# A change to a kernel

A Trainium2 kernel in Tile for eight cores. Each change is traced through the code before it is run; then its result is given, and at the end why.

## The inputs

From the reference program:

~~~python
kernel_name = 'mk_metaformer_d1_conv_nchw96_r2_35d614'
~~~

The reference program's inputs, by name, type and shape, before any split over the cores:

~~~text
x: bfloat16 [4, 48, 128, 128]
L0_conv_w_pc: bfloat16 [12, 12, 3, 3]
L0_conv_w_in: bfloat16 [254, 48, 1, 1]
L0_conv_fft_w: bfloat16 [254, 1, 1, 8, 5]
L0_conv_w_out: bfloat16 [48, 127, 1, 1]
L0_ffn_W1: bfloat16 [192, 48]
L0_ffn_b1: bfloat16 [192]
L0_ffn_W2: bfloat16 [48, 192]
L0_ffn_b2: bfloat16 [48]
~~~

## The kernel

This version passes the check below. Lines that stand in the diff are not repeated here, as marked.

~~~python
import numpy as np
import concourse.bass as bass
from concourse import mybir
from concourse.libnrt import PhysicalAddress, logical_to_physical_core_id
from concourse.replica_groups import get_dma_mask_from_physical
ACT = mybir.ActivationFunctionType
ALU = mybir.AluOpType
AX = mybir.AxisListType
F32, F16, BF16, U16 = mybir.dt.float32, mybir.dt.float16, mybir.dt.bfloat16, mybir.dt.uint16
NODE = 128
MAGIC = float(2**31)
GS = 16.0
def input_shard_spec():
    return {"x": (("core_a", "core_b"), None, None, None)}
def _basis():
    n = np.arange(8)
    B, idx, seen = [], [], set()
    for k1 in range(8):
        for k2 in range(8):
            if (k1, k2) in seen:
                continue
            m = ((-k1) % 8, (-k2) % 8)
            seen |= {(k1, k2), m}
            ph = 2 * np.pi * (k1 * n[:, None] + k2 * n[None, :]) / 8
            kk = (k1, k2) if k2 <= 4 else m
            c, s = np.cos(ph).ravel(), np.sin(ph).ravel()
            B.append(c / np.linalg.norm(c))
            idx.append(kk)
            if m != (k1, k2):
                B.append(s / np.linalg.norm(s))
                idx.append(kk)
    return np.array(B), idx
def _constants():
    B, idx = _basis()
    F = np.zeros((8, 2, 8, 2, 64))
    for p in range(2):
        F[:, p, :, p, :] = B.T.reshape(8, 8, 64)
    F = F.reshape(128, 128)
    G = F.T * GS
    sel = np.zeros((128, 128))
    for f, (a, b) in enumerate(idx):
        for p in range(2):
            if b in (0, 4):
                sel[a * 5 + b, p * 64 + f] += 0.5 / GS
                sel[((-a) % 8) * 5 + b, p * 64 + f] += 0.5 / GS
            else:
                sel[a * 5 + b, p * 64 + f] += 1.0 / GS
    C = 48 * np.eye(48) - 1
    Cm = np.zeros((128, 96))
# ... lines 50 to 58 stand in the diff
    V, S, P, T = nc.vector, nc.scalar, nc.gpsimd, nc.tensor
    cdata = _constants()
    cdram = nc.inline_tensor(cdata, name="kconst")
    mk = np.zeros((2, 128, 2), np.float32)
# ... lines 63 to 74 stand in the diff
                              mybir.DependencyInfo(mybir.DependencyClass.NoSync, mybir.DependencyReason.DATA),
                              reason="accumulation groups of one bank in turn")
        pid = nc.sync.partition_id()
# ... lines 78 to 398 stand in the diff
~~~

## The check

Each version is built for the chip and then run in the instruction-level simulator with its race detector on. The run must end, and the outputs must be finite and agree with the reference within bounds. A version can fail by a data race, a semaphore race, a deadlock, NaN or inf, wrong values, a read of memory that it has not written, or a refusal by the build. The simulator fills memory that was never written with NaN and refuses most reads of bytes that still belong to an earlier tile. Tile gives a tile its slot at its first write; tiles of one tag take their slots in the order in which the code first writes them, while other ready work may be reordered; a deadlock over slots is found when the kernel is built.

## Change 1, to the kernel above

~~~diff
--- before.py
+++ after.py
@@ -50,9 +50,12 @@
     Cm[0:48, 0:48] = C
     Cm[64:112, 48:96] = C
     msk = np.zeros((128, 8))
-    for p in range(96):
-        msk[p, p // 12] = 1
-    return np.concatenate([np.eye(128), F, G, sel, Cm, msk], axis=1).astype(np.float16)
+    ex = np.zeros((128, 128))
+    for e in range(2):
+        for k in range(48):
+            msk[e * 64 + k, e * 4 + k // 12] = 1
+            ex[k % 12, e * 64 + k] = 1
+    return np.concatenate([Cm, np.eye(128), ex, msk, F, G, sel], axis=1).astype(np.float16)
 def kernel(tc, ins, outs):
     nc = tc.nc
     x, out = ins["x"], outs[0]
@@ -63,12 +66,13 @@
     mk[1, 112:, 0] = 1.0
     mk[0, :16, 1] = 1.0
     mdram = nc.inline_tensor(mk, name="kmask")
+    zdram = nc.inline_tensor(np.zeros((16, 2048), np.float32), name="kzero")
     with (
         tc.sbuf_pool(name="persist", bufs=1) as pp,
         tc.sbuf_pool(name="work", bufs=2) as wp,
         tc.psum_pool(name="ps", bufs=1) as ps,
     ):
-        def bank(tag, bufs):
+        def bank():
             return ps.tile([128, 512], F32, name="bank", tag="bank", bufs=8)
         def after(later, earlier):
             tc.add_manual_dep(later.ins, earlier.ins.name,
@@ -78,321 +82,349 @@
         half = nc.sync.snap(pid % 2)
         xr = pp.tile([128, 4, 8, 8, 16], BF16, name="xr")
         xs = pp.tile([128, 4, 8, 8, 16], BF16, name="xs")
-        xh = pp.tile([128, 8, 8, 16], BF16, name="xh")
+        xh = pp.tile([48, 8, 8, 16], BF16, name="xh")
         masks = pp.tile([128, 2], F32, name="masks")
-        V.memset(xh[0:48], 0.0)
-        zdram = nc.inline_tensor(np.zeros((16, 2048), np.float32), name="kzero")
+        cs = pp.tile([128, cdata.shape[1]], F16, name="cs")
+        V.memset(xh[:], 0.0)
+        NC1 = 96 + 128 + 128 + 8
+        nc.scalar.dma_start(out=cs[:, 0:NC1], in_=cdram[:, 0:NC1])
         for p in (48, 112):
             nc.scalar.dma_start(out=xr[p:p + 16].rearrange("p q r w c -> p (q r w c)").bitcast(F32), in_=zdram[:, :])
-        cs = pp.tile([128, cdata.shape[1]], F16, name="cs")
-        nc.scalar.dma_start(out=cs[:], in_=cdram[:, :])
-        for q in range(4):
+        xv = x[0, :, bass.ds(half * 64, 64), :].rearrange("c (q s r) w -> c q s (r w)", q=4, s=2)
+        for q0, q1 in ((0, 1), (1, 2), (2, 4)):
             for s in range(2):
-                nc.sync.dma_start(
-                    out=xr[s * 64:s * 64 + 48, q],
-                    in_=x[0, :, bass.ds(half * 64 + (s * 32 + q * 8), 8), :].rearrange("c r (w k) -> c r w k", k=16),
-                )
+                nc.sync.dma_start(out=xr[s * 64:s * 64 + 48, q0:q1].rearrange("p q r w c -> p q (r w c)"),
+                                  in_=xv[:, q0:q1, s])
         for r in (0, 7):
-            nc.sync.dma_start(out=xh[0:48, :, r, :],
+            nc.sync.dma_start(out=xh[:, :, r, :],
                               in_=x[0, :, bass.ds(64 - half, 1), :].rearrange("c r (w k) -> c (r w) k", k=16))
         nc.sync.dma_start(out=masks[:], in_=mdram[bass.ds(half, 1), :, :].rearrange("o p k -> (o p) k"))
-        o = 0
-        I = cs[:, 0:128]
-        Fm = cs[:, 128:256]
-        Gm = cs[:, 256:384]
-        Sel = cs[:, 384:512]
-        Cm = cs[:, 512:608]
-        Msk = cs[:, 608:616]
-        wi = pp.tile([128, 2, 2, 64], BF16, name="wi")
+        Cm, I, Ex, Msk = cs[:, 0:96], cs[:, 96:224], cs[:, 224:352], cs[:, 352:360]
+        Fm, Gm, Sel = cs[:, 360:488], cs[:, 488:616], cs[:, 616:744]
+        wi = pp.tile([128, 2, 48], BF16, name="wi")
         fw = pp.tile([128, 2, 40], BF16, name="fw")
         wo = pp.tile([48, 128], BF16, name="wo")
-        w1a = pp.tile([128, 2, 64], BF16, name="w1a")
-        w1c = pp.tile([64, 2, 64], BF16, name="w1c")
-        w2 = pp.tile([48, 256], BF16, name="w2")
+        w1a = pp.tile([128, 48], BF16, name="w1a")
+        w1c = pp.tile([64, 48], BF16, name="w1c")
+        w2 = pp.tile([48, 192], BF16, name="w2")
         wpc = pp.tile([12, 12, 9], BF16, name="wpc")
-        bias = pp.tile([128, 3], BF16, name="bias")
-        for t in (wi, wo, w1a, w1c):
-            P.memset(t[:], 0.0)
-        V.memset(bias[:], 0.0)
+        b1r = pp.tile([1, 192], BF16, name="b1r")
+        b2r = pp.tile([1, 48], BF16, name="b2r")
+        P.memset(wo[:, 96:128], 0.0)
         w_in, fft, w_out = ins["L0_conv_w_in"], ins["L0_conv_fft_w"], ins["L0_conv_w_out"]
         W1, b1, W2, b2 = ins["L0_ffn_W1"], ins["L0_ffn_b1"], ins["L0_ffn_W2"], ins["L0_ffn_b2"]
         w_in2 = w_in[:, :, :, :].rearrange("o c a b -> o (c a b)")
         fft2 = fft[:, :, :, :, :].rearrange("o a b r c -> o (a b r c)")
         nc.scalar.dma_start(out=wpc[:], in_=ins["L0_conv_w_pc"][:, :, :, :].rearrange("o i a b -> o i (a b)"))
+        nc.scalar.dma_start(out=cs[:, NC1:], in_=cdram[:, NC1:])
         for h in range(2):
-            nc.scalar.dma_start(out=wi[:, h, 0, 0:48], in_=w_in2[126 * h:126 * h + 128, :])
-            nc.scalar.dma_start(out=wi[:, h, 1, 0:48], in_=w_in2[126 * h:126 * h + 128, :])
-            nc.scalar.dma_start(out=fw[:, h, :], in_=fft2[126 * h:126 * h + 128, :])
+            nc.gpsimd.dma_start(out=wi[:, h, :], in_=w_in2[126 * h:126 * h + 128, :])
+            nc.gpsimd.dma_start(out=fw[:, h, :], in_=fft2[126 * h:126 * h + 128, :])
         nc.scalar.dma_start(out=wo[:, 0:127], in_=w_out[:, :, :, :].rearrange("o c a b -> o (c a b)"))
-        for d in range(2):
-            nc.sync.dma_start(out=w1a[:, d, 0:48], in_=W1[0:128, :])
-            nc.sync.dma_start(out=w1c[:, d, 0:48], in_=W1[128:192, :])
-            nc.sync.dma_start(out=bias[d * 64:d * 64 + 64, 1:2], in_=b1[128:192].rearrange("(p o) -> p o", o=1))
-            nc.sync.dma_start(out=bias[d * 64:d * 64 + 48, 2:3], in_=b2[0:48].rearrange("(p o) -> p o", o=1))
-        nc.sync.dma_start(out=bias[:, 0:1], in_=b1[0:128].rearrange("(p o) -> p o", o=1))
-        nc.sync.dma_start(out=w2[:, 0:192], in_=W2[:, :])
-        nc.sync.dma_start(out=w2[:, 192:256], in_=W2[:, 128:192])
+        nc.scalar.dma_start(out=w1a[:], in_=W1[0:128, :])
+        nc.scalar.dma_start(out=w1c[:], in_=W1[128:192, :])
+        nc.scalar.dma_start(out=w2[:], in_=W2[:, :])
+        nc.scalar.dma_start(out=b1r[:], in_=b1[:].rearrange("(o p) -> o p", o=1))
+        nc.scalar.dma_start(out=b2r[:], in_=b2[:].rearrange("(o p) -> o p", o=1))
         def quant(dst, src):
             V.tensor_scalar(out=dst.bitcast(U16), in0=src.bitcast(U16), scalar1=MAGIC, scalar2=MAGIC,
                             op0=ALU.add, op1=ALU.subtract)
-        wblk = pp.tile([96, 9, 8, 12], F16, name="wblk")
-        wpx = pp.tile([12, 9, 8, 12], BF16, name="wpx")
-        V.tensor_copy(out=wpx[:], in_=wpc[:].rearrange("o i t -> o t i").unsqueeze(2).to_broadcast([12, 9, 8, 12]))
-        wp_ps = bank("m", 2)
-        for t in range(9):
-            T.matmul(wp_ps[0:96, t * 12:(t + 1) * 12],
-                     lhsT=wpx[:, t].rearrange("o g i -> o (g i)"),
-                     rhs=I[0:12, 0:12], start=True, stop=True)
-        V.tensor_tensor(
-            out=wblk[:],
-            in0=wp_ps[0:96, 0:108].rearrange("p (t o) -> p t o", o=12).unsqueeze(2).to_broadcast([96, 9, 8, 12]),
-            in1=Msk[0:96, :].unsqueeze(1).unsqueeze(3).to_broadcast([96, 9, 8, 12]), op=ALU.mult)
+        xt = pp.tile([128, 4, 8, 2, 64], F16, name="xt")
+        xt12 = pp.tile([128, 960], F16, name="xt12")
+        P.memset(xt[:, :, :, :, 48:64], 0.0)
+        x12 = xt12[:].rearrange("p (w g c) -> p w g c", w=8, g=10)
+        ss = pp.tile([128, 80], F32, name="ss1")
+        rst = pp.tile([128, 80], F32, name="rst1")
+        neghalf = pp.tile([128, 16], F32, name="neghalf")
+        eps1 = pp.tile([128, 1], F32, name="eps1")
+        dummy = pp.tile([128, 2], F32, name="dummy")
+        V.memset(eps1[:], 2304.0e-6)
+        V.memset(neghalf[:], -0.5)
+        S.activation(out=dummy[:, 0:1], in_=eps1[:], func=ACT.Sqrt)
+        def rstd1(k):
+            S.activation(out=rst[:, k], in_=ss[:, k], func=ACT.Sqrt, bias=eps1[:], scale=1.0 / 48)
+            V.reciprocal(out=rst[:, k], in_=rst[:, k])
+        def ln1(q):
+            V.tensor_copy(out=xs[:, q].rearrange("p w r c -> p r w c"), in_=xr[:, q])
+            dps = []
+            for w0 in (0, 4):
+                dp = bank()
+                dps.append(dp)
+                for j in range(4):
+                    T.matmul(dp[:, j * 96:(j + 1) * 96], lhsT=xs[:, q, w0 + j].rearrange("p r c -> p (r c)"), rhs=Cm,
+                             start=True, stop=True)
+                k0 = q * 16 + w0 * 2
+                sq = wp.tile([128, 384], F32, name="sq", bufs=4)
+                S.activation(out=sq[:], in_=dp[:, 0:384], func=ACT.Square)
+                V.tensor_reduce(out=ss[:, k0:k0 + 8], in_=sq[:].rearrange("p (k c) -> p k c", c=48), axis=AX.X, op=ALU.add)
+            rstd1(slice(q * 16, q * 16 + 16))
+            for w0, dp in zip((0, 4), dps):
+                k0 = q * 16 + w0 * 2
+                d4 = dp[:, 0:384].rearrange("p (w s c) -> p w s c", w=4, s=2)
+                r4 = rst[:, k0:k0 + 8].rearrange("p (w s) -> p w s", s=2).unsqueeze(3)
+                V.tensor_tensor(out=x12[:, w0:w0 + 4, 1 + 2 * q:3 + 2 * q, :], in0=d4[:, :, :, 0:12],
+                                in1=r4.to_broadcast([128, 4, 2, 12]), op=ALU.mult)
+                V.tensor_tensor(out=xt[:, q, w0:w0 + 4, :, 12:48], in0=d4[:, :, :, 12:48],
+                                in1=r4.to_broadcast([128, 4, 2, 36]), op=ALU.mult)
+        def ln1_halo():
+            xhp = bank()
+            for w in range(8):
+                T.matmul(xhp[:, w * 48:(w + 1) * 48], lhsT=xh[:, w].rearrange("p r c -> p (r c)"), rhs=Cm[0:48, 0:48],
+                         start=True, stop=True)
+            sq = wp.tile([128, 384], F32, name="sq", bufs=4)
+            S.activation(out=sq[:], in_=xhp[:, 0:384], func=ACT.Square)
+            V.tensor_reduce(out=ss[:, 64:72], in_=sq[:].rearrange("p (w c) -> p w c", w=8), axis=AX.X, op=ALU.add)
+            rstd1(slice(64, 72))
+            for e in range(2):
+                rm = pp.tile([128, 8], F32, name=f"rm{e}")
+                V.tensor_scalar(out=rm[:], in0=rst[:, 64:72], scalar1=masks[:, e:e + 1], scalar2=None, op0=ALU.mult)
+                V.tensor_tensor(out=x12[:, :, 9 * e, :],
+                                in0=xhp[:, 0:384].rearrange("p (w c) -> p w c", w=8)[:, :, 0:12],
+                                in1=rm[:].unsqueeze(2).to_broadcast([128, 8, 12]), op=ALU.mult)
+        wblk = pp.tile([128, 9, 2, 64], F16, name="wblk")
+        P.memset(wblk[:], 0.0)
+        w12 = pp.tile([12, 9, 12], F16, name="w12")
+        def conv_weights():
+            wa = bank()
+            for t in range(9):
+                T.matmul(wa[0:12, t * 12:(t + 1) * 12], lhsT=wpc[:, :, t], rhs=I[0:12, 0:12], start=True, stop=True)
+            V.tensor_copy(out=w12[:].rearrange("p t o -> p (t o)"), in_=wa[0:12, 0:108])
+            wb = bank()
+            T.matmul(wb[:, 0:108], lhsT=Ex[0:12, :], rhs=w12[:].rearrange("p t o -> p (t o)"), start=True, stop=True)
+            for e in range(2):
+                V.tensor_tensor(
+                    out=wblk[:, :, e, 0:48].rearrange("p t (g o) -> p t g o", g=4),
+                    in0=wb[:, 0:108].rearrange("p (t o) -> p t o", o=12).unsqueeze(2).to_broadcast([128, 9, 4, 12]),
+                    in1=Msk[:, e * 4:e * 4 + 4].unsqueeze(1).unsqueeze(3).to_broadcast([128, 9, 4, 12]), op=ALU.mult)
+        XPs, cvs = [], []
+        for h in range(2):
+            XPs.append(pp.tile([128, 6, 130], F16, name=f"XP{h}"))
+            cvs.append(pp.tile([128, 8, 64], F16, name=f"cv{h}"))
+            P.memset(XPs[h][:], 0.0)
+        def conv(h):
+            XP, cv = XPs[h], cvs[h]
+            for w0 in (0, 4):
+                tp = bank()
+                prev = None
+                for j in range(4):
+                    b = (w0 + j) * 120 + (1 + 4 * h) * 12
+                    for e in range(2):
+                        rows = slice(e * 64, e * 64 + 48)
+                        c0 = j * 96
+                        own = (16, 96, 0, 80) if e == 0 else (0, 80, 48, 128)
+                        halo = (0, 16, -12, 112, 128) if e == 0 else (80, 96, 12, 0, 16)
+                        m = T.matmul(tp[rows, c0 + own[0]:c0 + own[1]], lhsT=xt12[:, b:b + 48],
+                                     rhs=I[:, own[2]:own[3]], start=True, stop=True)
+                        T.matmul(tp[rows, c0 + halo[0]:c0 + halo[1]], lhsT=xt12[:, b + halo[2]:b + halo[2] + 48],
+                                 rhs=I[:, halo[3]:halo[4]], start=True, stop=True)
+                for e in range(2):
+                    rows = slice(e * 64, e * 64 + 48)
+                    S.copy(out=XP[rows, :, 1 + w0 * 16:65 + w0 * 16].rearrange("p r (w c) -> p w r c", c=16),
+                           in_=tp[rows, 0:384].rearrange("p (w r c) -> p w r c", w=4, r=6))
+            cp = bank()
+            for t in range(9):
+                dy, dx = t // 3, t % 3
+                T.matmul(cp[:], lhsT=wblk[:, t].rearrange("p e c -> p (e c)"),
+                         rhs=XP[:, dy:dy + 4, dx:dx + 128], start=t == 0, stop=t == 8)
+            S.copy(out=cv[:].rearrange("p w (r c) -> p r w c", r=4),
+                   in_=cp[:].rearrange("p (r w c) -> p r w c", r=4, w=8))
+            tb = bank()
+            for w in range(8):
+                for e in range(2):
+                    T.matmul(tb[e * 64:e * 64 + 64, w * 48:w * 48 + 48], lhsT=cv[:, w], rhs=I[:, e * 64:e * 64 + 48],
+                             start=True, stop=True)
+            for k in range(2):
+                S.copy(out=xt[:, 2 * h + k, :, :, 0:12],
+                       in_=tb[:, 0:384].rearrange("p (w k s c) -> p k w s c", w=8, k=2, s=2)[:, k])
         WinT = pp.tile([128, 2, 2, 128], F16, name="WinT")
-        P.memset(WinT[:], 0.0)
-        wi_ps = bank("m", 2)
-        for h in range(2):
-            T.matmul(wi_ps[:, h * 128:h * 128 + 127], lhsT=wi[:, h].rearrange("p d c -> p (d c)"),
-                     rhs=I[:, h:h + 127], start=True, stop=True)
-        for d in range(2):
-            S.copy(out=WinT[d * 64:d * 64 + 64, d, :, 0:127],
-                   in_=wi_ps[d * 64:d * 64 + 64, 0:256].rearrange("p (h c) -> p h c", h=2)[:, :, 0:127])
         fwT = pp.tile([40, 2, 128], F16, name="fwT")
-        V.memset(fwT[:], 0.0)
-        fw_ps = bank("m", 2)
-        for h in range(2):
-            T.matmul(fw_ps[0:40, h * 128:h * 128 + 127], lhsT=fw[:, h, :], rhs=I[:, h:h + 127], start=True, stop=True)
-        V.tensor_copy(out=fwT[:, :, 0:127], in_=fw_ps[0:40, 0:256].rearrange("p (h c) -> p h c", h=2)[:, :, 0:127])
         Wf = pp.tile([128, 256], F32, name="Wf")
-        wf_ps = bank("m", 2)
-        T.matmul(wf_ps[:, 0:256], lhsT=Sel[0:40, :], rhs=fwT[:].rearrange("p h c -> p (h c)"), start=True, stop=True)
-        V.tensor_copy(out=Wf[:], in_=wf_ps[:, 0:256])
         woT = pp.tile([128, 2, 128], F16, name="woT")
         cwT = pp.tile([128, 48], F16, name="cwT")
-        P.memset(woT[:], 0.0)
-        wo_ps = bank("m", 2)
-        T.matmul(wo_ps[:, 0:48], lhsT=wo[:, :], rhs=I[0:48, 0:48], start=True, stop=True)
-        T.matmul(wo_ps[:, 64:112], lhsT=wo[:, :], rhs=Cm[0:48, 0:48], start=True, stop=True)
-        S.mul(out=woT[:, 0, 0:48], in_=wo_ps[:, 0:48], mul=GS)
-        S.mul(out=woT[:, 1, 64:112], in_=wo_ps[:, 0:48], mul=GS)
-        S.mul(out=cwT[:], in_=wo_ps[:, 64:112], mul=GS)
         w1r = pp.tile([128, 3, 128], F16, name="w1r")
         W1T = pp.tile([128, 3, 128], F16, name="W1T")
-        P.memset(w1r[:], 0.0)
-        w1_ps = bank("m", 2)
-        T.matmul(w1_ps[:, 0:128], lhsT=w1a[:].rearrange("p d c -> p (d c)"), rhs=I, start=True, stop=True)
-        T.matmul(w1_ps[:, 128:192], lhsT=w1c[:].rearrange("p d c -> p (d c)"), rhs=I[0:64, 0:64], start=True, stop=True)
-        for d in range(2):
-            r = slice(d * 64, d * 64 + 64)
-            V.tensor_copy(out=w1r[r, d, :], in_=w1_ps[r, 0:128])
-            V.tensor_copy(out=w1r[r, 2, d * 64:d * 64 + 64], in_=w1_ps[r, 128:192])
-        quant(W1T[:], w1r[:])
         w2r = pp.tile([128, 3, 128], F16, name="w2r")
         W2T = pp.tile([128, 3, 128], F16, name="W2T")
-        P.memset(w2r[:], 0.0)
-        w2_ps = bank("m", 2)
-        T.matmul(w2_ps[:, 0:48], lhsT=w2[:, 0:128], rhs=I[0:48, 0:48], start=True, stop=True)
-        T.matmul(w2_ps[:, 64:112], lhsT=w2[:, 128:256],
-                 rhs=I[0:48, 0:48], start=True, stop=True)
-        for d in range(2):
-            r = slice(d * 64, d * 64 + 64)
-            V.tensor_copy(out=w2r[:, d, d * 64:d * 64 + 48], in_=w2_ps[:, 0:48])
-            V.tensor_copy(out=w2r[r, 2, d * 64:d * 64 + 48], in_=w2_ps[r, 64:112])
-        quant(W2T[:], w2r[:])
         bq = pp.tile([128, 3], F32, name="bq")
         b16 = pp.tile([128, 3], F16, name="b16")
-        V.tensor_copy(out=b16[:], in_=bias[:])
-        quant(b16[:], b16[:])
-        V.tensor_copy(out=bq[:], in_=b16[:])
-        xt = pp.tile([128, 4, 8, 2, 64], F16, name="xt")
-        xt12 = pp.tile([128, 8 * 10 * 12 + 32], F16, name="xt12")
-        P.memset(xt[:, :, :, :, 48:64], 0.0)
-        P.memset(xt12[:], 0.0)
-        x12 = xt12[:, 0:960].rearrange("p (w g c) -> p w g c", w=8, g=10)
-        sq = pp.tile([128, 4, 8, 96], F32, name="sq1")
-        ss = pp.tile([128, 72], F32, name="ss1")
-        rst = pp.tile([128, 72], F32, name="rst1")
-        neghalf = pp.tile([128, 72], F32, name="neghalf")
-        V.memset(neghalf[:], -0.5)
-        V.memset(ss[:], 1.0)
-        eps1 = pp.tile([128, 1], F32, name="eps1")
-        V.memset(eps1[:], 2304.0e-6)
-        def rstd1(dst, src):
-            S.activation(out=dst, in_=src, func=ACT.Sqrt, bias=eps1[:], scale=1.0 / 48)
-            V.reciprocal(out=dst, in_=dst)
-        def rstd(dst, src, eps, n):
+        for t in (WinT, woT, w1r, w2r, fwT, b16):
+            P.memset(t[:], 0.0)
+        def weights_a():
+            wps = bank()
+            for d in range(2):
+                r = slice(d * 64, d * 64 + 48)
+                for h in range(2):
+                    T.matmul(wps[r, h * 128:h * 128 + 127], lhsT=wi[:, h, :], rhs=I[:, h:h + 127], start=True, stop=True)
+                V.tensor_copy(out=WinT[r, d, :, 0:127],
+                              in_=wps[r, 0:256].rearrange("p (h c) -> p h c", h=2)[:, :, 0:127])
+            fps = bank()
+            for h in range(2):
+                T.matmul(fps[0:40, h * 128:h * 128 + 127], lhsT=fw[:, h, :], rhs=I[:, h:h + 127], start=True, stop=True)
+            V.tensor_copy(out=fwT[:, :, 0:127], in_=fps[0:40, 0:256].rearrange("p (h c) -> p h c", h=2)[:, :, 0:127])
+            fps2 = bank()
+            T.matmul(fps2[:, 0:256], lhsT=Sel[0:40, :], rhs=fwT[:].rearrange("p h c -> p (h c)"), start=True, stop=True)
+            V.tensor_copy(out=Wf[:], in_=fps2[:, 0:256])
+        def weights_b():
+            wps = bank()
+            T.matmul(wps[:, 0:48], lhsT=wo[:, :], rhs=I[0:48, 0:48], start=True, stop=True)
+            T.matmul(wps[:, 64:112], lhsT=wo[:, :], rhs=Cm[0:48, 0:48], start=True, stop=True)
+            S.mul(out=woT[:, 0, 0:48], in_=wps[:, 0:48], mul=GS)
+            S.mul(out=woT[:, 1, 64:112], in_=wps[:, 0:48], mul=GS)
+            S.mul(out=cwT[:], in_=wps[:, 64:112], mul=GS)
+            w1p, w2p, bp = bank(), bank(), bank()
+            T.matmul(w2p[:, 0:48], lhsT=w2[:, 0:128], rhs=I[0:48, 0:48], start=True, stop=True)
+            T.matmul(bp[:, 0:1], lhsT=b1r[:, 0:128], rhs=I[0:1, 0:1], start=True, stop=True)
+            for d in range(2):
+                r, rf = slice(d * 64, d * 64 + 48), slice(d * 64, d * 64 + 64)
+                T.matmul(w1p[r, 0:128], lhsT=w1a[:], rhs=I, start=True, stop=True)
+                T.matmul(w1p[r, 128:192], lhsT=w1c[:], rhs=I[0:64, 0:64], start=True, stop=True)
+                S.copy(out=w1r[r, d, :], in_=w1p[r, 0:128])
+                S.copy(out=w1r[r, 2, d * 64:d * 64 + 64], in_=w1p[r, 128:192])
+                T.matmul(w2p[rf, 64:112], lhsT=w2[:, 128:192], rhs=I[0:48, 0:48], start=True, stop=True)
+                S.copy(out=w2r[:, d, d * 64:d * 64 + 48], in_=w2p[:, 0:48])
+                S.copy(out=w2r[rf, 2, d * 64:d * 64 + 48], in_=w2p[rf, 64:112])
+                T.matmul(bp[rf, 1:2], lhsT=b1r[:, 128:192], rhs=I[0:1, 0:1], start=True, stop=True)
+                T.matmul(bp[r, 2:3], lhsT=b2r[:, :], rhs=I[0:1, 0:1], start=True, stop=True)
+                S.copy(out=b16[r, 2:3], in_=bp[r, 2:3])
+            S.copy(out=b16[:, 0:2], in_=bp[:, 0:2])
+            quant(W1T[:], w1r[:])
+            quant(W2T[:], w2r[:])
+            quant(b16[:], b16[:])
+            V.tensor_copy(out=bq[:], in_=b16[:])
+        def rstd2(dst, src, eps, n):
             P.tensor_scalar(out=dst, in0=src, scalar1=1.0 / 48, scalar2=2304.0 * eps, op0=ALU.mult, op1=ALU.add)
             P.tensor_tensor(out=dst, in0=dst, in1=neghalf[:, 0:n], op=ALU.pow)
-        xhp = bank("m", 2)
-        for w in range(8):
-            T.matmul(xhp[:, w * 48:(w + 1) * 48], lhsT=xh[0:48, w].rearrange("p r c -> p (r c)"), rhs=Cm[0:48, 0:48],
-                     start=True, stop=True)
-        xhsq = pp.tile([128, 384], F32, name="xhsq")
-        S.activation(out=xhsq[:], in_=xhp[:, 0:384], func=ACT.Square)
-        V.tensor_reduce(out=ss[:, 64:72], in_=xhsq[:].rearrange("p (w c) -> p w c", w=8), axis=AX.X, op=ALU.add)
-        rstd1(rst[:, 64:72], ss[:, 64:72])
-        for e in range(2):
-            rm = pp.tile([128, 8], F32, name=f"rm{e}")
-            V.tensor_scalar(out=rm[:], in0=rst[:, 64:72], scalar1=masks[:, e:e + 1], scalar2=None, op0=ALU.mult)
-            V.tensor_tensor(out=x12[:, :, 9 * e, :], in0=xhp[:, 0:384].rearrange("p (w c) -> p w c", w=8)[:, :, 0:12],
-                            in1=rm[:].unsqueeze(2).to_broadcast([128, 8, 12]), op=ALU.mult)
-        for q in range(4):
-            V.tensor_copy(out=xs[:, q].rearrange("p w r c -> p r w c"), in_=xr[:, q])
+        tqs = []
+        for k in range(2):
+            tqs.append(pp.tile([128, 8, 2, 64], F16, name=f"tq{k}"))
+            P.memset(tqs[k][:, :, :, 48:64], 0.0)
+        gs = {}
+        def front(q):
+            XF = wp.tile([128, 8, 128], F16, name="XF")
+            zf = wp.tile([128, 8, 2, 256], F16, name="zf")
+            ga = wp.tile([128, 2, 8, 128], F16, name="ga")
+            g = wp.tile([128, 2, 8, 128], F16, name="g")
+            gs[q] = g
+            tq = tqs[q % 2]
             for w0 in (0, 4):
-                dp = bank("z", 2)
+                fp = bank()
                 for j in range(4):
-                    T.matmul(dp[:, j * 96:(j + 1) * 96], lhsT=xs[:, q, w0 + j].rearrange("p r c -> p (r c)"), rhs=Cm, start=True, stop=True)
-                k0 = q * 16 + w0 * 2
-                S.activation(out=sq[:, q, w0:w0 + 4, :].rearrange("p w c -> p (w c)"), in_=dp[:, 0:384], func=ACT.Square)
-                V.tensor_reduce(out=ss[:, k0:k0 + 8],
-                                in_=sq[:, q, w0:w0 + 4, :].rearrange("p w (s c) -> p (w s) c", s=2),
-                                axis=AX.X, op=ALU.add)
-                rstd1(rst[:, k0:k0 + 8], ss[:, k0:k0 + 8])
-                d4 = dp[:, 0:384].rearrange("p (w s c) -> p w s c", w=4, s=2)
-                r4 = rst[:, k0:k0 + 8].rearrange("p (w s) -> p w s", s=2).unsqueeze(3)
-                V.tensor_tensor(out=xt[:, q, w0:w0 + 4, :, 12:48], in0=d4[:, :, :, 12:48],
-                                in1=r4.to_broadcast([128, 4, 2, 36]), op=ALU.mult)
-                V.tensor_tensor(out=x12[:, w0:w0 + 4, 1 + q:9:4, :], in0=d4[:, :, :, 0:12],
-                                in1=r4.to_broadcast([128, 4, 2, 12]), op=ALU.mult)
-        XP = pp.tile([128, 10, 130], F16, name="XP")
-        P.memset(XP[:], 0.0)
-        hp = bank("a", 1)
-        for e, sh, r in ((0, 0, 112), (1, 24, 0)):
-            for w in range(8):
-                T.matmul(hp[:, e * 128 + w * 16:e * 128 + w * 16 + 16], lhsT=xt12[:, w * 120 + sh:w * 120 + sh + 128],
-                         rhs=I[:, r:r + 16], start=True, stop=True)
-        S.copy(out=XP[0:96, 0:10:9, 1:129], in_=hp[0:96, 0:256].rearrange("p (e c) -> p e c", e=2))
-        for w0 in (0, 4):
-            tp = bank("b", 1)
-            for j in range(4):
-                b = (w0 + j) * 120 + 12
-                T.matmul(tp[:, j * 128:(j + 1) * 128], lhsT=xt12[:, b:b + 128], rhs=I, start=True, stop=True)
-            S.copy(out=XP[0:96, 1:9, 1 + w0 * 16:65 + w0 * 16].rearrange("p r (w c) -> p w r c", c=16),
-                   in_=tp[0:96, :].rearrange("p (w r c) -> p w r c", w=4, r=8))
-        cv = pp.tile([96, 8, 128], F16, name="cv")
-        for r0 in (0, 4):
-            cp = bank("h", 2)
-            for t in range(9):
-                dy, dx = t // 3, t % 3
-                T.matmul(cp[0:96, :], lhsT=wblk[:, t].rearrange("p g c -> p (g c)"),
-                         rhs=XP[0:96, r0 + dy:r0 + dy + 4, dx:dx + 128], start=t == 0, stop=t == 8)
-            S.copy(out=cv[:, :, r0 * 16:r0 * 16 + 64].rearrange("p w (r c) -> p r w c", r=4),
-                   in_=cp[0:96, :].rearrange("p (r w c) -> p r w c", r=4, w=8))
-        for w0 in (0, 4):
-            tp = bank("m", 2)
-            for j in range(4):
-                T.matmul(tp[:, j * 96:(j + 1) * 96], lhsT=cv[:, w0 + j], rhs=I[0:96, 0:96], start=True, stop=True)
-            for s in range(2):
-                S.copy(out=xt[:, :, w0:w0 + 4, s, 0:12],
-                       in_=tp[:, 0:384].rearrange("p (w s q c) -> p s q w c", w=4, s=2, q=4)[:, s])
-        recv = pp.tile([128, 8, 4, 1024], BF16, name="recv")
-        with tc.collective(replica_groups=[list(range(8))], shared_outs=[recv[:]], sems=4) as cc:
-            for q in range(4):
-                XF = wp.tile([128, 8, 128], F16, name="XF")
-                for w0 in (0, 4):
-                    fp = bank("m", 2)
-                    for j in range(4):
-                        T.matmul(fp[:, j * 128:(j + 1) * 128], lhsT=xt[:, q, w0 + j].rearrange("p s c -> p (s c)"),
-                                 rhs=Fm, start=True, stop=True)
-                    S.copy(out=XF[:, w0:w0 + 4, :].rearrange("p w f -> p (w f)"), in_=fp[:])
-                zf = wp.tile([128, 8, 2, 256], F16, name="zf")
-                for w in range(8):
-                    zp = bank("z", 2)
+                    T.matmul(fp[:, j * 128:(j + 1) * 128], lhsT=xt[:, q, w0 + j].rearrange("p s c -> p (s c)"),
+                             rhs=Fm, start=True, stop=True)
+                S.copy(out=XF[:, w0:w0 + 4, :].rearrange("p w f -> p (w f)"), in_=fp[:])
+                for w in range(w0, w0 + 4):
+                    zp = bank()
                     T.matmul(zp[:], lhsT=XF[:, w, :], rhs=WinT[:].rearrange("p s h c -> p (s h c)"), start=True, stop=True)
                     V.tensor_tensor(out=zf[:, w], in0=zp[:].rearrange("p (s c) -> p s c", s=2),
                                     in1=Wf[:].unsqueeze(1).to_broadcast([128, 2, 256]), op=ALU.mult)
-                ga = wp.tile([128, 2, 8, 128], F16, name="ga")
-                g = wp.tile([128, 2, 8, 128], F16, name="g")
                 for s in range(2):
-                    for w0 in (0, 4):
-                        ap_, bp_ = bank("a", 1), bank("b", 1)
-                        for j in range(4):
-                            T.matmul(ap_[:, j * 128:(j + 1) * 128], lhsT=zf[:, w0 + j, s, 0:128], rhs=Gm, start=True, stop=True)
-                            T.matmul(bp_[:, j * 128:(j + 1) * 128], lhsT=zf[:, w0 + j, s, 128:256], rhs=Gm, start=True, stop=True)
-                        gav = ga[:, s, w0:w0 + 4].rearrange("p w k -> p (w k)")
-                        S.activation(out=gav, in_=ap_[:], func=ACT.Gelu)
-                        V.scalar_tensor_tensor(out=g[:, s, w0:w0 + 4].rearrange("p w k -> p (w k)"), in0=bp_[:],
-                                               scalar=1.0 / GS, in1=gav, op0=ALU.mult, op1=ALU.mult)
-                tq = wp.tile([128, 8, 2, 64], F16, name="tq")
-                tn = wp.tile([128, 8, 2, 64], F16, name="tn")
-                P.memset(tq[:, :, :, 48:64], 0.0)
-                sq2 = wp.tile([128, 2, 384], F32, name="sq2")
-                ss2 = wp.tile([128, 16], F32, name="ss2")
-                rs2 = wp.tile([128, 16], F32, name="rs2")
-                for hf in range(2):
-                    dp = bank("m", 2)
-                    prev = None
+                    ap_, bp_ = bank(), bank()
                     for j in range(4):
-                        w = hf * 4 + j
-                        for s in range(2):
-                            c0 = j * 96 + s * 48
-                            m0 = T.matmul(dp[:, c0:c0 + 48], lhsT=xs[:, q, w].rearrange("p r c -> p (r c)"),
-                                          rhs=Cm[:, s * 48:s * 48 + 48], start=True, stop=False)
-                            m1 = T.matmul(dp[:, c0:c0 + 48], lhsT=g[:, s, w], rhs=cwT[:], start=False, stop=True)
-                            if prev is not None:
-                                after(m0, prev)
-                            prev = m1
-                    S.activation(out=sq2[:, hf], in_=dp[:, 0:384], func=ACT.Square)
-                    k = slice(hf * 8, hf * 8 + 8)
-                    V.tensor_reduce(out=ss2[:, k], in_=sq2[:, hf].rearrange("p (k c) -> p k c", c=48), axis=AX.X, op=ALU.add)
-                    rstd(rs2[:, k], ss2[:, k], 1e-5, 8)
-                    V.tensor_tensor(out=tn[:, hf * 4:hf * 4 + 4, :, 0:48],
-                                    in0=dp[:, 0:384].rearrange("p (w s c) -> p w s c", w=4, s=2),
-                                    in1=rs2[:, k].rearrange("p (w s) -> p w s", s=2).unsqueeze(3).to_broadcast([128, 4, 2, 48]),
-                                    op=ALU.mult)
-                    quant(tq[:, hf * 4:hf * 4 + 4, :, 0:48], tn[:, hf * 4:hf * 4 + 4, :, 0:48])
-                ob = wp.tile([128, 8, 8, 16], BF16, name="ob")
-                for hf in range(2):
-                    w0 = hf * 4
-                    tp = bank("m", 2)
+                        T.matmul(ap_[:, j * 128:(j + 1) * 128], lhsT=zf[:, w0 + j, s, 0:128], rhs=Gm, start=True, stop=True)
                     for j in range(4):
-                        T.matmul(tp[:, j * 128:(j + 1) * 128], lhsT=tq[:, w0 + j].rearrange("p s c -> p (s c)"), rhs=I,
-                                 start=True, stop=True)
-                    tT = wp.tile([128, 512], F16, name="tT")
-                    S.copy(out=tT[:], in_=tp[:])
-                    hq = wp.tile([128, 3, 512], F16, name="hq")
-                    for m in range(3):
-                        hps = bank("h", 2)
-                        T.matmul(hps[:], lhsT=W1T[:, m], rhs=tT[:], start=True, stop=True)
-                        h16 = wp.tile([128, 512], F16, name="h16", bufs=3)
-                        S.copy(out=h16[:], in_=hps[:])
-                        hr = wp.tile([128, 512], F16, name="hr", bufs=3)
-                        bc = bq[:, 0:1] if m < 2 else bq[:, 1:2]
-                        V.tensor_scalar(out=hr[:], in0=h16[:], scalar1=bc, scalar2=0.0, op0=ALU.add, op1=ALU.max)
-                        quant(hq[:, m], hr[:])
-                    yp = bank("m", 2)
-                    for m in range(3):
-                        T.matmul(yp[:], lhsT=W2T[:, m], rhs=hq[:, m], start=m == 0, stop=m == 2)
-                    y16 = wp.tile([128, 512], F16, name="y16")
-                    S.copy(out=y16[:], in_=yp[:])
-                    yb = wp.tile([128, 512], F16, name="yb")
-                    V.tensor_scalar(out=yb[:], in0=y16[:], scalar1=bq[:, 2:3], scalar2=None, op0=ALU.add)
-                    xp2 = bank("h", 2)
+                        T.matmul(bp_[:, j * 128:(j + 1) * 128], lhsT=zf[:, w0 + j, s, 128:256], rhs=Gm, start=True, stop=True)
+                    gav = ga[:, s, w0:w0 + 4].rearrange("p w k -> p (w k)")
+                    S.activation(out=gav, in_=ap_[:], func=ACT.Gelu)
+                    V.scalar_tensor_tensor(out=g[:, s, w0:w0 + 4].rearrange("p w k -> p (w k)"), in0=bp_[:],
+                                           scalar=1.0 / GS, in1=gav, op0=ALU.mult, op1=ALU.mult)
+                dp = bank()
+                prev = None
+                for j in range(4):
                     for s in range(2):
-                        T.matmul(xp2[:], lhsT=woT[:, s], rhs=g[:, s, w0:w0 + 4].rearrange("p w k -> p (w k)"),
-                                 start=s == 0, stop=False)
-                    T.matmul(xp2[:], lhsT=I, rhs=xs[:, q, w0:w0 + 4].rearrange("p w r c -> p (w r c)"), start=False, stop=True)
-                    V.tensor_tensor(out=ob[:, :, w0:w0 + 4, :].rearrange("p r w c -> p w r c"),
-                                    in0=xp2[:].rearrange("p (w r c) -> p w r c", w=4, r=8),
-                                    in1=yb[:].rearrange("p (w r c) -> p w r c", w=4, r=8), op=ALU.add)
-                for arm in tc.SwitchCoreId([mybir.EngineType.Pool, mybir.EngineType.SP], n=NODE):
-                    me = arm.logical % 8
-                    root = logical_to_physical_core_id(arm.logical - me, arm.node_id_4, trn_type="TRN2")
-                    if me == 0:
-                        nc.gpsimd.dma_start(out=recv[:, 0, q, :], in_=ob[:].rearrange("p r w c -> p (r w c)"))
-                        n = sum(
-                            get_dma_mask_from_physical(
-                                logical_to_physical_core_id(arm.logical + r, arm.node_id_4, trn_type="TRN2"), root
-                            ).bit_count() for r in range(1, 8))
+                        c0 = j * 96 + s * 48
+                        m0 = T.matmul(dp[:, c0:c0 + 48], lhsT=xs[:, q, w0 + j].rearrange("p r c -> p (r c)"),
+                                      rhs=Cm[:, s * 48:s * 48 + 48], start=True, stop=False)
+                        m1 = T.matmul(dp[:, c0:c0 + 48], lhsT=g[:, s, w0 + j], rhs=cwT[:], start=False, stop=True)
+                        if prev is not None:
+                            after(m0, prev)
+                        prev = m1
+                sq2 = wp.tile([128, 384], F32, name="sq2")
+                ss2 = wp.tile([128, 8], F32, name="ss2")
+                rs2 = wp.tile([128, 8], F32, name="rs2")
+                tn = wp.tile([128, 4, 2, 48], F16, name="tn")
+                S.activation(out=sq2[:], in_=dp[:, 0:384], func=ACT.Square)
+                V.tensor_reduce(out=ss2[:], in_=sq2[:].rearrange("p (k c) -> p k c", c=48), axis=AX.X, op=ALU.add)
+                rstd2(rs2[:], ss2[:], 1e-5, 8)
+                V.tensor_tensor(out=tn[:], in0=dp[:, 0:384].rearrange("p (w s c) -> p w s c", w=4, s=2),
+                                in1=rs2[:].rearrange("p (w s) -> p w s", s=2).unsqueeze(3).to_broadcast([128, 4, 2, 48]),
+                                op=ALU.mult)
+                quant(tq[:, w0:w0 + 4, :, 0:48], tn[:])
+        def back(q):
+            g, tq = gs[q], tqs[q % 2]
+            ob = wp.tile([128, 8, 8, 16], BF16, name="ob")
+            for w0 in (0, 4):
+                tp = bank()
+                for j in range(4):
+                    T.matmul(tp[:, j * 128:(j + 1) * 128], lhsT=tq[:, w0 + j].rearrange("p s c -> p (s c)"), rhs=I,
+                             start=True, stop=True)
+                tT = wp.tile([128, 512], F16, name="tT")
+                S.copy(out=tT[:], in_=tp[:])
+                h16 = wp.tile([128, 3, 512], F16, name="h16")
+                hq = wp.tile([128, 3, 512], F16, name="hq")
+                for m in range(3):
+                    hps = bank()
+                    T.matmul(hps[:], lhsT=W1T[:, m], rhs=tT[:], start=True, stop=True)
+                    S.copy(out=h16[:, m], in_=hps[:])
+                V.tensor_scalar(out=h16[:, 0:2], in0=h16[:, 0:2], scalar1=bq[:, 0:1], scalar2=0.0, op0=ALU.add, op1=ALU.max)
+                V.tensor_scalar(out=h16[:, 2], in0=h16[:, 2], scalar1=bq[:, 1:2], scalar2=0.0, op0=ALU.add, op1=ALU.max)
+                quant(hq[:], h16[:])
+                yp = bank()
+                for m in range(3):
+                    T.matmul(yp[:], lhsT=W2T[:, m], rhs=hq[:, m], start=m == 0, stop=m == 2)
+                y16 = wp.tile([128, 512], F16, name="y16")
+                S.copy(out=y16[:], in_=yp[:])
+                yb = wp.tile([128, 512], F16, name="yb")
+                V.tensor_scalar(out=yb[:], in0=y16[:], scalar1=bq[:, 2:3], scalar2=None, op0=ALU.add)
+                xp2 = bank()
+                for s in range(2):
+                    T.matmul(xp2[:], lhsT=woT[:, s], rhs=g[:, s, w0:w0 + 4].rearrange("p w k -> p (w k)"),
+                             start=s == 0, stop=False)
+                T.matmul(xp2[:], lhsT=I, rhs=xs[:, q, w0:w0 + 4].rearrange("p w r c -> p (w r c)"), start=False, stop=True)
+                V.tensor_tensor(out=ob[:, :, w0:w0 + 4, :].rearrange("p r w c -> p w r c"),
+                                in0=xp2[:].rearrange("p (w r c) -> p w r c", w=4, r=8),
+                                in1=yb[:].rearrange("p (w r c) -> p w r c", w=4, r=8), op=ALU.add)
+            return ob
+        recv = pp.tile([128, 8, 4, 1024], BF16, name="recv")
+        ov = out[:, :, :, :].rearrange("b c (h q s r) w -> q s c b h (r w)", h=2, q=4, s=2)
+        def send(cc, q, ob):
+            obf = ob[:].rearrange("p r w c -> p (r w c)")
+            for arm in tc.SwitchCoreId([mybir.EngineType.Pool, mybir.EngineType.SP], n=NODE):
+                me = arm.logical % 8
+                root = logical_to_physical_core_id(arm.logical - me, arm.node_id_4, trn_type="TRN2")
+                if me == 0:
+                    n = sum(
+                        get_dma_mask_from_physical(
+                            logical_to_physical_core_id(arm.logical + r, arm.node_id_4, trn_type="TRN2"), root
+                        ).bit_count() for r in range(1, 8))
+                    for s in range(2):
+                        nc.sync.dma_start(out=ov[q, s, :, 0, 0], in_=obf[s * 64:s * 64 + 48])
+                    if q == 0:
                         cc.wait_entry_barrier(synchronizes=[recv[:]])
-                        cc.wait_inc(cc.sems[q], n, acquire=[recv[:]])
-                        for r in range(8):
-                            for s in range(2):
-                                row = (r % 2) * 64 + s * 32 + q * 8
-                                nc.sync.dma_start(
-                                    out=out[r // 2, :, row:row + 8, :].rearrange("c r w -> c (r w)"),
-                                    in_=recv[s * 64:s * 64 + 48, r, q, :])
-                    else:
-                        pa = PhysicalAddress.from_phys(root, node_id=arm.node_id_4)
-                        cc.remote_dma(recv[:, me, q, :], ob[:].rearrange("p r w c -> p (r w c)"),
-                                      remote_sem=cc.sems[q], pid=pa.pnc, routing_id=pa.rid,
-                                      dma_engine_mask=get_dma_mask_from_physical(int(arm) % 128, root))
+                    cc.wait_inc(cc.sems[q], n, acquire=[recv[:]])
+                    for s in range(2):
+                        r = slice(s * 64, s * 64 + 48)
+                        nc.sync.dma_start(out=ov[q, s, :, :, 1], in_=recv[r, 1:8:2, q])
+                        nc.sync.dma_start(out=ov[q, s, :, 1:4, 0], in_=recv[r, 2:8:2, q])
+                else:
+                    pa = PhysicalAddress.from_phys(root, node_id=arm.node_id_4)
+                    cc.remote_dma(recv[:, me, q, :], obf,
+                                  remote_sem=cc.sems[q], pid=pa.pnc, routing_id=pa.rid,
+                                  dma_engine_mask=get_dma_mask_from_physical(int(arm) % 128, root))
+        with tc.collective(replica_groups=[list(range(8))], shared_outs=[recv[:]], sems=4) as cc:
+            conv_weights()
+            ln1(0)
+            ln1(1)
+            ln1_halo()
+            ln1(2)
+            conv(0)
+            ln1(3)
+            S.activation(out=dummy[:, 1:2], in_=rst[:, 63:64], func=ACT.Gelu)
+            weights_a()
+            front(0)
+            conv(1)
+            weights_b()
+            for q in range(4):
+                ob = back(q)
+                if q < 3:
+                    front(q + 1)
+                send(cc, q, ob)
~~~

### Trace

1. Hunks in order.
- Constants: `ex` is added, `msk` is re-indexed by e and k, and the columns are reordered to `Cm, I, ex, msk, F, G, sel`.
- `zdram` moves up. `bank()` becomes one tag with 8 slots.
- Loads: `xh` shrinks to 48 partitions, `cs` loads in two DMAs, x rows are regrouped as (q s r), and weights move to other queues without duplicates.
- LN1 becomes `ln1(q)` and `ln1_halo`, and `xt12` loses its memset and tail.
- Conv is redone by half, with `XPs`, `cvs` and `wblk` on 128 partitions.
- Weights go through `weights_a` and `weights_b`, with bias rows passed through the PE.
- The main loop splits into `front`, `back` and `send`. `tq` is persistent, h16 is altered in place, and the output goes through `ov`.
- Core 0 no longer copies into `recv[:, 0]`, and its barrier wait stands only under `q == 0`.

2. Constants. The widths 96+128+128+8 = 360 equal `NC1`. Fm takes 360:488, Gm 488:616 and Sel 616:744, and the total is 744. The slices match the concatenation. `Sel`, `Fm` and `Gm` lie in the second DMA, which precedes their readers in the code. Closed.

3. Input rows. `xv` splits 64 rows as q*16+s*8+r. The target `p q (r w c)` is 1024 contiguous elements per q, and the source (r w) is 8*128 = 1024. `xs[:, q]` copies all 128 partitions of `xr[:, q]`. Who writes 48:64 and 112:128? The two `zdram` DMAs do: 2048 fp32 equal 4096 bf16. `xh` is memset over all 48 partitions before rows 0 and 7 arrive, and its lhsT uses those 48. Closed.

4. `xt12` has no memset now; is any column read unwritten? It has 8*10*12 = 960 columns. `ln1(q)` writes groups `1+2q:3+2q` and `ln1_halo` writes groups 0 and 9.
- `conv(0)`: b = w*120+12. Own covers groups 1..4, the -12 halo groups 0..3, and the +12 halo groups 2..5.
- Group 5 is the first group of q=2, and `ln1(2)` stands before `conv(0)`; the halo too.
- `conv(1)`: b = w*120+60, with groups 4..9 in all, after `ln1(3)`. The last column for w=7 is 840+60+12+48 = 960, in bounds.
All closed by the call order in the `with` block.

5. Conv geometry. For e=0, pixel columns 0:80 (rows 0..4) go to positions 16:96, and row 7 of the previous group goes to 0:16. That is rows -1..4, giving outputs 0..3. For e=1, rows 3..7 go to 0:80 and row 0 of the next group goes to 80:96, giving outputs 4..7. Group index 2q+s is spatially consecutive, so neighbours are right. Every column 0:96 per j is written on 48 rows, and the copy reads only `rows`. `XP` is zeroed first, so columns 0 and 129 and rows 48:64 are zero. Output starts 0 and 64 with M=48 are column tiles of the allowed kind.

6. Conv weights. `wa` gives [i, o] per tap. `Ex` spreads i to partition e*64+k with k%12 = i. The mask keeps g = k//12 in block e. So `wblk[e*64+g*12+i, t, e, g*12+o]` is the tap weight, and the rest is zero. `cp` has K=128, N=4*128=512, exactly one bank. `tb` returns pixel e*64+(r*16+c) with column w*48+(2k+s)*12+c, which matches the split `(w k s c)`. Values land in `xt[:, 2h+k, w, s, 0:12]`. `front(0)` and `front(1)` need `conv(0)`; `front(2)` and `front(3)` need `conv(1)`, called before the loop. Channels 12:48 come from `ln1`, and 48:64 from the memset. Closed.

7. LN1 statistics. `ss` has 80 columns: 0:64 by q, 64:72 by halo. `rstd1` reads just the written slices. `rst[:, 63:64]`, read by the dummy Gelu, is written by `ln1(3)`. A halo pixel with zero variance gives a finite 1/sqrt(eps), times zero. Closed.

8. Weights. `wps[r, ...]` writes 48 rows at 0 and 64, and WinT is memset elsewhere. `w1p` [48,128] and [48,64] feed `w1r`, which is also memset. `w2[:, 128:192]` has M=64, filling `rf`. In `bp`, column 0 is written on 128 rows and column 1 on both `rf` halves before `S.copy(out=b16[:, 0:2]`. Column 2 is read only on `r`. ScalarE reads between PE writes of one bank raise a collision question: these are one tile each, and Tile orders same-bank pairs of two engines. `start=True` clears only bits, as the Trainium skill's PSUM page states, and no group there accumulates across another's start. `wo[:, 96:128]` is memset before the DMA of 0:127, so column 127 is defined. Closed.

9. PSUM slots. There are eight 2 KiB banks and one tag, so at most eight tiles are live at once. The longest local holds are `ln1` (two dps), `ap_` with `bp_`, and `weights_b` (four). Every reader of a tile stands within a few `bank()` calls of its first write, and none needs a tile eight later. `weights_b` first-writes w2p and bp before w1p, still only four live. No cycle over slots.

10. Accumulation. In `front`, `dp` keeps `after(m0, prev)`, so the pairs of one bank run in turn. `cp`, `yp` and `xp2` each hold one group in a bank. Closed.

11. Work tiles with two slots. `g` of q=2 takes the slot of q=0, last read in `back(0)`, issued earlier. `tqs[0]` is rewritten in `front(2)` after `back(0)`; these are tracked accesses, and columns 48:64 keep their zeros. `ob` of q=2 needs `send(0)`, which precedes `back(1)`. h16 is biased in place with identical input and output patterns, so the partial-overlap warning on 2-port modes does not apply. Rounding stays fp16 at the same points.

12. SBUF. `recv` takes 64 KiB; `xr`, `xs` and `xt` take 24 KiB; the work tags are near 31 KiB times two plus 6 KiB for `sq`. The rest is small, far below 208 KiB.

13. Output and collective. Core r has b = r//2 and h = r%2. `recv[r, 1:8:2, q]` goes to b 0..3, h=1; `recv[r, 2:8:2, q]` to b 1..3, h=0; b=0, h=0 comes from `obf`. Slot 0 of `recv` is never read. Shapes are [48,4,1024] and [48,3,1024], and rows h*64+q*16+s*8+r match step 3.

14. Is the single `wait_entry_barrier` enough? The entry happens once per collective, and `send(0)` precedes the others. Each q keeps its own `cc.sems[q]` with the same n, and `acquire=[recv[:]]` stands before each read. Senders do not wait on core 0's later work in the printed lines. The builder's internal rule for the barrier is not printed, so that stays a small residual.

15. Weighing. No fault was found. The riskiest new access is the unmemset `xt12` read by `conv(0)` at group 5, closed by `ln1(2)` standing before it. Next is the single barrier wait, closed by program order and the separate semaphores. The forecast is a pass.

Verdict before the run: it passes the check (chance of passing: 83 in 100).

### Result

The version read memory that it had not written, or went out of bounds.

~~~text
concourse.bass_interp.WorkerFailure: Worker process crashed during simulation: 1 (exit code 1), 2 (exit code 1), 3 (exit code 1), 4 (exit code 1), 5 (exit code 1), 6 (exit code 1), 7 (exit code 1), 8 (exit code 1)
Worker 1 raised RuntimeError: Attempt to read data for sbuf tensor cwT_169 (id: 37) accessed memory that's uninitialized
(The other workers' errors are in this exception's `raised`, and on stderr.)
~~~

## Trying a fix

The message of worker 1 says that a read of the SBUF tensor `cwT_169` met memory never written. The only write of `cwT` is `S.mul(out=cwT[:], ...)` in `weights_b`, and it has no memset. Its readers are the matmuls with `rhs=cwT[:]` in `front`, which add the mixed channels to `dp`. The change's call list runs `front(0)`, then `conv(1)`, then `weights_b()`, so the four products of `w0` 0 precede the write in the code, and no dependency can make them wait. The old code built `cwT` before its loop. A repair must put that write before `front(0)`. Moving the call does so; a memset would give wrong values. `woT`, `W1T`, `W2T` and `bq`, also finished there, are read only in `back`; `WinT` and `Wf` come from `weights_a` in time.

~~~diff
--- before.py
+++ after.py
@@ -421,7 +421,7 @@
             S.activation(out=dummy[:, 1:2], in_=rst[:, 63:64], func=ACT.Gelu)
             weights_a()
+            weights_b()
             front(0)
             conv(1)
-            weights_b()
             for q in range(4):
                 ob = back(q)
~~~

With `weights_b()` before `front(0)`, every read of `cwT` follows its write and waits for it. `weights_b` needs only `wo`, the FFN weights, the bias rows and `cs`, all loaded earlier. It takes four banks of eight and releases them through its own copies, so no slot cycle arises, and SBUF use is unchanged. The remaining risk is a second fault hidden until now, in the conv halves, the reordered output or the single entry-barrier wait. A pass is likely. Chance of passing: 86 in 100.

The patched version passed the check.

The run confirms that this order passes; the patched version was not run on a chip. The patch cures the fault. It gives up only having `front(0)` and `conv(1)` traced ahead of the FFN weights; moving just the `wo` bank with its two matmuls and three `S.mul` lines into `weights_a` should mend it too, but that was not run. "the four products of `w0` 0" is false: `j` and `s` give eight, so 16 in `front(0)`.

## Why change 1 failed

Python calls emit instructions in call order, and Tile derives a read-after-write edge only from a write already traced. The later `S.mul` is itself ordered behind the matmuls, as a write after a read. Before the change the write stood in straight-line setup code ahead of the loop over q.

A chip would be harmed too: q=0 would multiply `g` by whatever SBUF held, and the statistics behind `tq` would be wrong.

The trace in hindsight. Step 8 went wrong. It checked some of the tiles that `weights_a` and `weights_b` fill or read and ended "Closed." without mentioning `cwT` or setting the place of `weights_b()` against the readers. Step 10 looked at `dp` in `front` only for group order and passed over the operand `rhs=cwT[:]`.

The call-order test was applied to `xt12` in step 4 and `xt` in step 6, but not to the weight tiles. Listing what `front` reads (`xt`, `Fm`, `WinT`, `Wf`, `Gm`, `xs`, `Cm`, `cwT`, `neghalf`) against the printed call list would have shown the gap. Step 15 therefore named the wrong riskiest access.

Step 1 is also wrong that `bank()` becomes one tag with 8 slots: the `return` line with `tag="bank"` and `bufs=8` is unchanged in the diff, and only the unused arguments `tag` and `bufs` go. This has no part in the failure.

Step 14 is right that `acquire=[recv[:]]` guards each read: `wait_inc` by default executes nothing itself, but core 0's later accesses of `recv` wait for the count. The patched version keeps that code and passes.

To carry over. When a change moves setup code into functions called between compute stages, list every tile each stage reads and find its writer earlier in the call list; a write traced after the read gives that read nothing to wait for.
